# A change to a kernel

A Trainium2 kernel in raw Bass. Each change is traced through the code before it is run; then its result is given, and at the end why.

## The inputs

From the reference program:

~~~python
kernel_name = 'mk_adaln_d1_jaxref_r8_02c83b'
~~~

The reference program's inputs, by name, type and shape:

~~~text
L0_attn_x: float32 [2, 512, 512]
L0_attn_wq: float32 [512, 4096]
L0_attn_wk: float32 [512, 1024]
L0_attn_wv: float32 [512, 1024]
L0_attn_wo: float32 [4096, 512]
L0_ffn_w12: float32 [1024, 512]
L0_ffn_b12: float32 [1024]
L0_ffn_w3: float32 [512, 512]
L0_ffn_b3: float32 [512]
L0_c: float32 [2, 512]
L0_wmod: float32 [512, 3072]
~~~

## The kernel

This version passes the check below. Parts that the changes do not touch are left out, as marked.

~~~python
import concourse.bass as bass
from concourse import mybir
from contextlib import ExitStack
import numpy as np
B, T, HID = 2, 512, 512
H, KV, HD = 32, 8, 128
FF = 512
P = 128
TT = T // P
KC = HID // P
REP = H // KV
STEPS = B * REP
EPS = 1e-5
SCALE = 1.0 / float(np.sqrt(HD))
MASKED = -1.0e30
LOWEST = -3.0e38
ROW_W = [P * (i + 1) for i in range(TT)]
ROW_AT = [sum(ROW_W[:i]) for i in range(TT)]
ROWS = sum(ROW_W)
COL_W = [T - P * j for j in range(TT)]
COL_AT = {0: 0, 1: COL_W[0], 3: COL_W[0] + COL_W[1], 2: COL_W[0] + COL_W[1] + COL_W[3]}
T_BANKS = [(0, T), (T, 2 * T), (2 * T, ROWS)]
def adaln_block(nc, x, wq, wk, wv, wo, w12, b12, w3, b3, c, wmod, cos_t, sin_t, mask_t, ident_t, out):
    f32, f32r, i32 = mybir.dt.float32, mybir.dt.float32r, mybir.dt.int32
    ALU, ACT = mybir.AluOpType, mybir.ActivationFunctionType
    x_tiles = x.rearrange("b (i p) f -> p (b i) f", p=P)
    out_tiles = out.rearrange("b (i p) f -> p (b i) f", p=P)
    wq_v = wq.rearrange("(k p) n -> p k n", p=P)
# ... lines 29 to 31 left out
    wmod_v = wmod.rearrange("(k p) n -> p k n", p=P)
# ... lines 33 to 35 left out
    with st:
        def sb(name, shape, dt=f32):
            return st.enter_context(nc.sbuf_tensor(name, shape, dt))
        def sem(name):
            return st.enter_context(nc.semaphore(name))
        cos_sb = sb("cos_sb", [P, T])
        sin_sb = sb("sin_sb", [P, T])
        mask_sb = sb("mask_sb", [P, T])
        ident = sb("ident", [P, P])
        acc = sb("acc", [P, B * TT, HID])
        wq_raw = sb("wq_raw", [P, KC, REP * HD])
# ... lines 47 to 49 left out
        hT = [sb(f"hT_{s}", [P, KC, B * T], f32r) for s in ("hi", "lo")]
        wq_s = [sb(f"wq_{s}", [P, REP, KC, HD], f32r) for s in ("hi", "lo")]
        wk_s = [sb(f"wk_{s}", [P, KC, HD], f32r) for s in ("hi", "lo")]
        wv_s = [sb(f"wv_{s}", [P, KC, HD], f32r) for s in ("hi", "lo")]
        with nc.sbuf_tensor("wmod_a", [P, KC, 2 * HID], f32) as wmod_a:
            pass
        wo_s = [sb(f"wo_{s}", [P, REP, HID], f32r) for s in ("hi", "lo")]
        wmod_b = acc[:, :, :].rearrange("p (k a) n -> p k (a n)", k=KC)
        kT = [sb(f"kT_{s}", [P, B, T], f32r) for s in ("hi", "lo")]
        v_s = [sb(f"v_{s}", [P, B, TT, HD], f32r) for s in ("hi", "lo")]
        qT = [sb(f"qT_{s}", [P, 2, T], f32r) for s in ("hi", "lo")]
        attn = [sb(f"attn_{s}", [P, STEPS, T], f32r) for s in ("hi", "lo")]
        pT = [sb(f"pT_{s}", [P, ROWS], f32r) for s in ("hi", "lo")]
        probs = sb("probs", [P, 2, ROWS])
        q_tmp = sb("q_tmp", [P, 2, 2, T])
        k_tmp = sb("k_tmp", [P, 2, T])
# ... lines 66 to 69 left out
        mod = sb("mod", [P, 6 * KC, B])
        one_plus = sb("one_plus", [P, 2 * KC, B])
        gate_sign = sb("gate_sign", [P, 2 * KC, B])
        gate = sb("gate", [P, 2 * KC, B])
        b12T = sb("b12T", [P, 2 * FF // P])
        neg_b1 = sb("neg_b1", [P, FF // P])
        stats = sb("stats", [P, B * TT, 6])
# ... lines 77 to 86 left out
        def bank(name):
            return st.enter_context(nc.psum_tensor(name, [P, 512], f32))
        s_row1, s_row20, s_row3 = bank("s_row1"), bank("s_row20"), bank("s_row3")
        t_col0, t_col13 = bank("t_col0"), bank("t_col13")
        q_bank, x_bank, o_bank = bank("q_bank"), bank("x_bank"), bank("o_bank")
        s_out = [s_row20[:, ROW_W[2]:T], s_row1[:, 0:ROW_W[1]], s_row20[:, 0:ROW_W[2]], s_row3[:, :]]
        t_out = {0: t_col0[:, :], 1: t_col13[:, 0:COL_W[1]], 3: t_col13[:, COL_W[1]:T],
                 2: s_row1[:, T - COL_W[2]:T]}
        t_banks = [t_col0[:, :], t_col13[:, :], s_row1[:, T - COL_W[2]:T]]
        ln_banks = [[s_row1, s_row20, s_row3, t_col0], [t_col13, q_bank, o_bank, s_row1]]
        tables_in, x_in, c_in, wmod_in, wmod_b_in, b_in = (
            sem("tables_in"), [sem(f"x_in{b}") for b in range(B)], sem("c_in"), sem("wmod_in"),
            sem("wmod_b_in"), sem("b_in"))
        wq_in, wk_in, wv_in, wo_in = sem("wq_in"), sem("wk_in"), sem("wv_in"), sem("wo_in")
        wq_hi, wq_lo, wk_hi, wk_lo = sem("wq_hi"), sem("wq_lo"), sem("wk_hi"), sem("wk_lo")
        wv_hi, wv_lo, wo_hi, wo_lo = sem("wv_hi"), sem("wv_lo"), sem("wo_hi"), sem("wo_lo")
        dve_chain = sem("dve_chain")
        c_exped, c_ready, mod_made, mod_read, mod_ready = (
            sem("c_exped"), sem("c_ready"), sem("mod_made"), sem("mod_read"), sem("mod_ready"))
        stats_made, moments_ready, norm_ready = sem("stats_made"), sem("moments_ready"), sem("norm_ready")
        x_normed, x_turned, h_ready, h_hi, h_lo = (
            sem("x_normed"), sem("x_turned"), sem("h_ready"), sem("h_hi"), sem("h_lo"))
        k_proj, k_copied, k_cos, k_sin, k_sum, k_hi, k_lo = (
            sem("k_proj"), sem("k_copied"), sem("k_cos"), sem("k_sin"), sem("k_sum"), sem("k_hi"), sem("k_lo"))
        v_proj, v_copied, v_turned, v_hi, v_lo = (
# ... lines 112 to 143 left out
        gate_w = [[k_tmp[:, 0, :], k_tmp[:, 1, :]], [cos_sb[:, :], sin_sb[:, :]]]
        b3_w = vT[:, :]
        gate_b3_w = [mask_sb[:, :], vT[:, :]]
        PARTS = [(0, 0), (0, 1), (1, 0)]
        def need(eng, s, per, g, off):
            if isinstance(g, int):
                if per * g + off > 0:
                    eng.wait_ge(s, per * g + off)
            elif per + off > 0:
                eng.wait_ge(s, g * per + off)
            else:
                assert per * (KV - 2) + off <= 0
# ... lines 156 to 169 left out
        block = st.enter_context(nc.Block())
        @block.sync
        def _(sp):
            for b in range(B):
                sp.dma_start(acc[:, TT * b:TT * (b + 1), :], x_tiles[:, TT * b:TT * (b + 1), :]).then_inc(x_in[b], 16)
                if b == 0:
                    sp.dma_start(wmod_a[:, :, :], wmod_v[:, :, 0:2 * HID]).then_inc(wmod_in, 16)
            sp.dma_start(wk_raw[:, :, :], wk_v[:, :, 0:HD]).then_inc(wk_in, 16)
            sp.dma_start(wq_raw[:, :, :], wq_v[:, :, 0:REP * HD]).then_inc(wq_in, 16)
            sp.dma_start(wv_raw[:, :, :], wv_v[:, :, 0:HD]).then_inc(wv_in, 16)
            sp.wait_ge(x_turned, B * KC)
            sp.dma_start(wmod_b, wmod_v[:, :, 2 * HID:4 * HID]).then_inc(wmod_b_in, 16)
            sp.wait_ge(mod_made, 2)
            sp.dma_start(wmod_a[:, :, :], wmod_v[:, :, 4 * HID:6 * HID]).then_inc(wmod_in, 16)
            sp.dma_start(wo_raw[:, :, :], wo_v[:, 0:REP, :]).then_inc(wo_in, 16)
            def next_weights(g):
                need(sp, wk_lo, 1, g, 1)
                sp.dma_start(wk_raw[:, :, :], wk_v[:, :, bass.ds((g + 1) * HD, HD)]).then_inc(wk_in, 16)
                need(sp, wq_lo, REP, g, REP)
                sp.dma_start(wq_raw[:, :, :], wq_v[:, :, bass.ds((g + 1) * (REP * HD), REP * HD)]).then_inc(wq_in, 16)
                need(sp, wv_lo, 1, g, 1)
                sp.dma_start(wv_raw[:, :, :], wv_v[:, :, bass.ds((g + 1) * HD, HD)]).then_inc(wv_in, 16)
                need(sp, wo_lo, REP, g, REP)
                sp.dma_start(wo_raw[:, :, :], wo_v[:, bass.ds((g + 1) * REP, REP), :]).then_inc(wo_in, 16)
            next_weights(0)
            with sp.Fori(1, KV - 1) as g:
                next_weights(g)
            sp.wait_ge(wq_lo, REP * KV)
            sp.dma_start(wq_raw[:, :, :], w12_v[:, 0:4, :]).then_inc(w12_in[0], 16)
            sp.wait_ge(wk_lo, KV)
            sp.dma_start(x_ring[0], x_tiles[:, 0, :]).then_inc(xr_in[0], 16)
            sp.wait_ge(wv_lo, KV)
            sp.dma_start(x_ring[1], x_tiles[:, 1, :]).then_inc(xr_in[1], 16)
            sp.wait_ge(wo_lo, REP * KV)
            sp.dma_start(wo_raw[:, :, :], w12_v[:, 4:8, :]).then_inc(w12_in[1], 16)
            sp.wait_ge(v_turned, 2 * KV)
            sp.dma_start(b3_w, b3.rearrange("(a n) -> a n", a=1).to_broadcast([P, HID])).then_inc(b3_in, 16)
            for w in range(2, B * TT):
                sp.wait_ge(x1_made, w - 1)
                sp.dma_start(x_ring[w % 2], x_tiles[:, w, :]).then_inc(xr_in[w % 2], 16)
                if w == 3:
                    sp.wait_ge(f_turned, KC)
                    sp.dma_start(wq_raw[:, :, :], w3_v).then_inc(w3_in, 16)
            for w in range(B * TT):
                sp.wait_ge(y_made, w + 1)
                sp.dma_start(out_tiles[:, w, :], acc[:, w, :]).then_inc(y_stored, 16)
            sp.wait_ge(y_stored, 16 * B * TT)
        @block.tensor
        def _(pe):
            def product(dst, lhs, rhs, chunks):
                todo = [(cc, a, b) for cc in chunks for a, b in PARTS]
                for k, (cc, a, b) in enumerate(todo):
                    last = pe.matmul(dst, lhs(a, cc), rhs(b, cc), start=(k == 0), stop=(k == len(todo) - 1))
                return last
            def modulation(slab, first, count, dst):
                for m in range(count):
                    for k in range(KC):
                        last = pe.matmul(dst[:, 2 * (first + m):2 * (first + m) + 2], slab[:, k, m * P:(m + 1) * P],
                                         c_silu[:, k, :], start=(k == 0), stop=(k == KC - 1))
                last.then_inc(mod_made, 1)
            def project_k(g, b, m_off):
                need(pe, wk_lo, 1, g, m_off // 2 + 1)
                product(x_bank[:, :], lambda a, k: wk_s[a][:, k, :],
                        lambda a, k: hT[a][:, k, b * T:(b + 1) * T], range(KC)).then_inc(k_proj, 1)
            def project_v(g, b, m_off):
                need(pe, wv_lo, 1, g, m_off // 2 + 1)
                product(x_bank[:, :], lambda a, k: wv_s[a][:, k, :],
                        lambda a, k: hT[a][:, k, b * T:(b + 1) * T], range(KC)).then_inc(v_proj, 1)
            def turn_v(g, m_off):
                need(pe, v_copied, 2, g, m_off + 1)
                for i in range(TT):
                    last = pe.transpose(x_bank[:, i * P:(i + 1) * P], vT[:, i * P:(i + 1) * P], ident[:, :])
                last.then_inc(v_turned, 1)
            def project_q(g, j):
                ahead, b, h = head(j)
                need(pe, q_copied, STEPS, g, j)
                need(pe, wq_lo, REP, g, REP * ahead + h + 1)
                product(q_bank[:, :], lambda a, k: wq_s[a][:, h, k, :],
                        lambda a, k: hT[a][:, k, b * T:(b + 1) * T], range(KC)).then_inc(q_proj, 1)
# ... lines 249 to 296 left out
            def turn_f(u):
                if f_before[u] is not None:
                    pe.wait_ge(f_lo, f_before[u] + 1)
                src, rows = ((wq_raw, u), (wo_raw, u - KC), (wq_raw, u - 2 * KC))[u // KC]
                if u % KC == 0:
                    pe.wait_ge((*w12_in, w3_in)[u // KC], 16)
                for i in range(4):
                    last = pe.transpose(f_banks[u][:, i * P:(i + 1) * P], src[:, i, rows * P:(rows + 1) * P], ident[:, :])
                last.then_inc(f_turned, 1)
            def free_x_after_wo(g, w_off):
                need(pe, wo_added, STEPS, g, w_off)
            def group(g, first=False, last=False):
                for j in range(STEPS):
# ... lines 310 to 320 left out
                        turn_f(3)
                    if j == 0:
                        if first:
                            need(pe, v_lo, 2, g, 1)
                        else:
                            need(pe, v_lo, 2, g, 1)
                        project_k(g, 1, 1)
                    if j in (1, 2) and not first:
                        if j == 1:
                            need(pe, k_copied, 2, g, 2)
                        free_x_after_wo(g, STEPS * 0 - TT + 2 * (j - 1))
                        project_out(g, 1, 2 * (j - 1), x_bank[:, :], g_off=-1)
                    if first and j == 2:
                        need(pe, k_copied, 2, g, 2)
                        pe.wait_ge(wmod_b_in, 16)
                        modulation(wmod_b, 2 * KC, 2 * KC, x_bank)
                        pe.wait_ge(wmod_in, 32)
                        modulation(wmod_a, 4 * KC, 2 * KC, x_bank)
                    if j == 3:
                        if first:
                            pe.wait_ge(mod_read, 2)
                        else:
                            free_x_after_wo(g, 0)
                        project_v(g, 1, 1)
# ... lines 345 to 374 left out
                        turn_v(g, 2)
                    if last and j >= 6:
                        turn_f((1, 4)[j - 6])
            pe.wait_ge(tables_in, 64)
            pe.wait_ge(c_ready, 1)
            pe.wait_ge(wmod_in, 16)
            modulation(wmod_a, 0, KC, x_bank)
            modulation(wmod_a[:, :, HID:2 * HID], KC, KC, x_bank)
            for b in range(B):
                pe.wait_ge(x_normed, TT * (b + 1))
                for k in range(KC):
                    if b == 1 and k == KC - 1:
                        pe.wait_ge(h_ready, 1)
                    for i in range(TT):
                        last = pe.transpose(ln_banks[b][k][:, i * P:(i + 1) * P],
                                            acc[:, TT * b + i, k * P:(k + 1) * P], ident[:, :])
                    last.then_inc(x_turned, 1)
            pe.wait_ge(mod_read, 1)
            pe.wait_ge(h_lo, KC)
            project_k(0, 0, 0)
            pe.wait_ge(h_ready, B * KC)
            project_q(0, 0)
            pe.wait_ge(k_copied, 1)
            project_v(0, 0, 0)
            project_q(0, 1)
            turn_v(0, 0)
            pe.wait_ge(h_lo, B * KC)
            group(0, first=True)
            with pe.Fori(1, KV - 1) as g:
                group(g)
# ... lines 405 to 465 left out
        def _(dve):
            chain = [0]
            def link(ins):
                chain[0] += 1
                ins.then_inc(dve_chain, 1)
                dve.wait_ge(dve_chain, chain[0])
            def cosine_k(g, m_off):
                need(dve, k_copied, 2, g, m_off + 1)
                nc.vector.tensor_tensor(k_tmp[:, 0, :], k_tmp[:, 0, :], cos_sb[:, :], ALU.mult).then_inc(k_cos, 1)
            def cosine_q(g, j):
                need(dve, q_copied, STEPS, g, j + 1)
                part = q_tmp[:, j % 2, 0, :]
                nc.vector.tensor_tensor(part, part, cos_sb[:, :], ALU.mult).then_inc(q_cos, 1)
# ... lines 479 to 510 left out
            def v_low(g, b, m_off):
                need(dve, v_hi, 2, g, m_off + 1)
                nc.vector.tensor_tensor(v_flat[1][:, b, :], x_bank[:, :], v_flat[0][:, b, :].bitcast(f32),
                                        ALU.subtract).then_inc(v_lo, 1)
# ... lines 515 to 521 left out
            def group(g, first=False, last=False):
                for j in range(STEPS):
                    maxima(g, j)
                    if not (first and j == 0):
                        probs_low(g, j - 1)
                    normalise(g, j)
                    if last and j >= 6:
                        for u in ((0,), (2, 3))[j - 6]:
                            f_low(u)
                    if not (last and j + 2 >= STEPS):
                        cosine_q(g, j + 2)
                    if j in (1, 2) and not first:
                        add_out(g, TT + 2 * (j - 1), -TT + 2 * (j - 1))
                    if j in (5, 6):
                        add_out(g, 2 * (j - 5), 2 * (j - 5), first=first)
                    if j == 0:
                        cosine_k(g, 1)
                    if j == 4 and not last:
                        cosine_k(g, 2)
                    if first and j == 2:
                        dve.wait_ge(mod_made, 4)
                        nc.vector.tensor_copy(mod[:, 2 * KC:6 * KC, :].rearrange("p m b -> p (m b)"),
                                              x_bank[:, 4 * KC:12 * KC]).then_inc(mod_read, 1)
                        dve.wait_ge(mod_read, 2)
                        nc.vector.memset(acc[:, TT:2 * TT, :], 0.0)
                        nc.vector.tensor_scalar(one_plus[:, KC:2 * KC, :], mod[:, 4 * KC:5 * KC, :], 1.0, None, ALU.add)
                        for a, m in enumerate((2, 5)):
                            src = mod[:, m * KC:(m + 1) * KC, :]
                            sign = gate_sign[:, a * KC:(a + 1) * KC, :]
                            size = gate[:, a * KC:(a + 1) * KC, :]
                            link(nc.vector.tensor_scalar(sign, src, 0.0, 2.0, ALU.is_ge, ALU.mult))
                            link(nc.vector.tensor_scalar(sign, sign, -1.0, None, ALU.add))
                            link(nc.vector.tensor_tensor(size, src, sign, ALU.mult))
                            link(nc.vector.tensor_scalar(size, size, 0.25, None, ALU.max))
                            link(nc.vector.tensor_tensor(size, size, sign, ALU.mult))
                    if not (first and j == 0):
                        attn_low(g, j - 1)
                    if j in (1, 2) and not first:
                        add_out(g, TT + 2 * (j - 1) + 1, -TT + 2 * (j - 1) + 1)
                    if j in (5, 6):
                        add_out(g, 2 * (j - 5) + 1, 2 * (j - 5) + 1, first=first)
                    if j == 3:
                        v_low(g, 1, 1)
                    if j == 7 and not last:
                        v_low(g, 0, 2)
                    if last and j == 3:
                        dve.wait_ge(k_lo, 2 * KV)
                        for b in range(B):
                            spread_gate(0, b)
                    if last and j == 6:
                        f_low(1)
                        dve.wait_ge(q_sum, STEPS * KV)
                        for b in range(B):
                            spread_gate(1, b)
                        for w in range(2):
                            x1_stats(w)
                    if last and j == 7:
                        f_low(4)
# ... lines 580 to 585 left out
            def norm_scale(b, done):
                moments_of(b, done)
                w = slice(TT * b, TT * (b + 1))
                v, y, t = var_eps[:, w, :], rstd[:, w, :], newton[:, w, :]
                link(nc.vector.tensor_scalar(v, moments[:, w, 1:2], EPS, None, ALU.add))
                link(nc.vector.tensor_scalar(y.bitcast(i32), v.bitcast(i32), -0.5, float(0x5f3759df), ALU.mult, ALU.add))
                for _ in range(3):
                    link(nc.vector.tensor_tensor(t, y, y, ALU.mult))
                    link(nc.vector.scalar_tensor_tensor(out=t, in0=t, scalar=-0.5, in1=v, op0=ALU.mult, op1=ALU.mult))
                    link(nc.vector.scalar_tensor_tensor(out=y, in0=t, scalar=1.5, in1=y, op0=ALU.add, op1=ALU.mult))
                nc.vector.scalar_tensor_tensor(out=shift[:, w, :], in0=moments[:, w, 0:1], scalar=-1.0, in1=y,
                                               op0=ALU.mult, op1=ALU.mult).then_inc(norm_ready, 1)
# ... lines 598 to 604 left out
            def x1_stats(w):
                dve.wait_ge(x1_made, w + 1)
                nc.vector.bn_stats(stats[:, w, :], acc[:, w, :]).then_inc(stats_made, 1)
            dve.wait_ge(c_exped, 1)
            link(nc.vector.tensor_scalar(c_exp[:, :, :], c_exp[:, :, :], 1.0, None, ALU.add))
            link(nc.vector.reciprocal(c_silu[:, :, :], c_exp[:, :, :]))
            nc.vector.tensor_tensor(c_silu[:, :, :], c_silu[:, :, :], cT[:, :, :], ALU.mult).then_inc(c_ready, 1)
            def norm_x(b):
                dve.wait_ge(x_in[b], 16)
                for w in range(TT * b, TT * (b + 1)):
                    nc.vector.bn_stats(stats[:, w, :], acc[:, w, :]).then_inc(stats_made, 1)
                norm_scale(b, b + 1)
                for w in range(TT * b, TT * (b + 1)):
                    nc.vector.tensor_scalar(acc[:, w, :], acc[:, w, :], moments[:, w, 0:1], rstd[:, w, :],
                                            ALU.subtract, ALU.mult).then_inc(x_normed, 1)
            def modulate_x(b):
                for k in range(KC):
                    u = KC * b + k
                    dve.wait_ge(x_turned, u + 1)
                    if u >= 2:
                        dve.wait_ge(h_lo, u - 1)
                    nc.vector.tensor_scalar(k_tmp[:, u % 2, :], ln_banks[b][k][:, :], one_plus[:, k, b:b + 1],
                                            mod[:, k, b:b + 1], ALU.mult, ALU.add).then_inc(h_ready, 1)
            norm_x(0)
            norm_x(1)
            dve.wait_ge(mod_made, 2)
            nc.vector.tensor_copy(mod[:, 0:2 * KC, :].rearrange("p m b -> p (m b)"),
                                  x_bank[:, 0:4 * KC]).then_inc(mod_read, 1)
            dve.wait_ge(mod_read, 1)
            link(nc.vector.tensor_scalar(one_plus[:, 0:KC, :], mod[:, KC:2 * KC, :], 1.0, None, ALU.add))
            modulate_x(0)
            modulate_x(1)
            cosine_k(0, 0)
            cosine_q(0, 0)
            cosine_q(0, 1)
            v_low(0, 0, 0)
            group(0, first=True)
# ... lines 642 to 691 left out
        def _(act):
            def split_hi(dst, src, done):
                nc.scalar.activation(dst, src, ACT.Copy).then_inc(done, 1)
            def wq_high(g, h, g_off):
                need(act, wq_in, 16, g, 16 * (g_off + 1))
                need(act, q_proj, STEPS, g, STEPS * g_off - REP + h + 1)
                split_hi(wq_s[0][:, h, :, :], wq_raw[:, :, h * HD:(h + 1) * HD], wq_hi)
            def wk_high(g, g_off):
                need(act, wk_in, 16, g, 16 * (g_off + 1))
                need(act, k_proj, 2, g, 2 * g_off)
                split_hi(wk_s[0][:, :, :], wk_raw[:, :, :], wk_hi)
            def wv_high(g, g_off):
                need(act, wv_in, 16, g, 16 * (g_off + 1))
                need(act, v_proj, 2, g, 2 * g_off)
                split_hi(wv_s[0][:, :, :], wv_raw[:, :, :], wv_hi)
            def wo_high(g, r, first):
                need(act, wo_in, 16, g, 16)
                need(act, wo_made, STEPS, g, 0)
                if first:
                    act.wait_ge(mod_made, 4)
                split_hi(wo_s[0][:, r, :], wo_raw[:, r, :], wo_hi)
            def probs_high(g, j):
                need(act, attn_done, STEPS, g, j)
# ... lines 715 to 730 left out
            def q_copy(g, j):
                need(act, q_lo, STEPS, g, j - 1)
                need(act, q_proj, STEPS, g, j + 1)
                copy_turned(q_bank, q_tmp[:, j % 2, 0, :], q_tmp[:, j % 2, 1, :]).then_inc(q_copied, 1)
# ... lines 735 to 738 left out
            def q_high(g, j):
                need(act, scores_ready, 3 * STEPS, g, 3 * (j - 1))
                need(act, q_sum, STEPS, g, j + 1)
                split_hi(qT[0][:, j % 2, :], q_tmp[:, j % 2, 0, :], q_hi)
            def k_high(g, b, m_off):
                need(act, scores_ready, 3 * STEPS, g, 3 * REP * (m_off - 1))
                need(act, k_sum, 2, g, m_off + 1)
                split_hi(kT[0][:, b, :], k_tmp[:, 0, :], k_hi)
# ... lines 747 to 756 left out
                if j >= 0:
                    need(act, wo_made, STEPS, g, TT * (j // REP - 1))
                split_hi(attn[0][:, j % STEPS, :], o_bank[:, :], attn_hi)
            def f_high(u):
                act.wait_ge(f_turned, u + 1)
                split_hi(f_place(u)[0], f_banks[u][:, :], f_hi)
            def gate_copy(n, bank):
                act.wait_ge(gate_turned, n + 1)
                split_hi(gate_w[n // B][n % B], bank[:, :], gate_copied)
            def group(g, first=False, last=False):
                for j in range(STEPS):
                    if not (first and j == 0):
                        probs_high(g, j - 1)
                    exponents(g, j)
                    if not (last and j + 2 >= STEPS):
                        q_copy(g, j + 2)
                    if j == 1:
                        k_high(g, 1, 1)
                    if j == 5 and not last:
                        k_high(g, 0, 2)
                    if last and j == 4:
                        gate_copy(0, x_bank)
                    if last and j >= 6:
                        for u in ((0,), (2, 3))[j - 6]:
                            f_high(u)
                    if j == 0:
                        k_copy(g, 1)
                    if j == 4 and not last:
                        k_copy(g, 2)
                    if j == 3:
                        v_copy(g, 1)
                    if j == 7 and not last:
                        v_copy(g, 2)
                    if not (first and j == 0):
                        attn_high(g, j - 1)
                    if not (last and j + 2 >= STEPS):
                        q_high(g, j + 2)
                    if last and j == 4:
                        gate_copy(1, x_bank)
                    if last and j >= 6:
                        f_high((1, 4)[j - 6])
                    if j == 3:
                        v_high(g, 1, 1)
                    if j == 7 and not last:
                        v_high(g, 0, 2)
                    if j == 1 and not last:
                        wk_high(g, 1)
                    if j == 5 and not last:
                        wv_high(g, 1)
                    if j >= 4 and not last:
                        wq_high(g, j - 4, 1)
                    if j == 3:
                        for r in range(REP):
                            wo_high(g, r, first)
            act.dma_start(cT[:, :, 0], c[0, :].rearrange("(k p) -> p k", p=P), allow_slow_non_contiguous=True).then_inc(c_in, 16)
            act.dma_start(cT[:, :, 1], c[1, :].rearrange("(k p) -> p k", p=P), allow_slow_non_contiguous=True).then_inc(c_in, 16)
            for dst, src in ((ident, ident_t), (cos_sb, cos_t), (sin_sb, sin_t), (mask_sb, mask_t)):
                act.dma_start(dst[:, :], src).then_inc(tables_in, 16)
            act.dma_start(b12T[:, :], b12.rearrange("(m p) -> p m", p=P), allow_slow_non_contiguous=True).then_inc(b_in, 16)
            act.wait_ge(c_in, 32)
            nc.scalar.activation(c_exp[:, :, :], cT[:, :, :], ACT.Exp, scale=-1.0).then_inc(c_exped, 1)
            act.wait_ge(b_in, 16)
            nc.scalar.activation(neg_b1[:, :], b12T[:, 0:KC], ACT.Copy, scale=-1.0)
            wk_high(0, 0)
            for u in range(B * KC):
                if u == KC:
                    wq_high(0, 0, 0)
                b, k = u // KC, u % KC
                act.wait_ge(h_ready, u + 1)
                split_hi(hT[0][:, k, b * T:(b + 1) * T], k_tmp[:, u % 2, :], h_hi)
            wv_high(0, 0)
            for h in range(1, REP):
                wq_high(0, h, 0)
            act.wait_ge(h_lo, B * KC)
            k_copy(0, 0)
            q_copy(0, 0)
            v_copy(0, 0)
            k_high(0, 0, 0)
            q_copy(0, 1)
            q_high(0, 0)
            v_high(0, 0, 0)
            q_high(0, 1)
            group(0, first=True)
            with act.Fori(1, KV - 1) as g:
                group(g)
# ... lines 842 to 887 left out
        def _(pool):
            def split_lo(dst, src, hi, done):
                nc.gpsimd.tensor_tensor(dst, src, hi.bitcast(f32), ALU.subtract).then_inc(done, 1)
            def wq_low(g, h, g_off):
                need(pool, wq_hi, REP, g, REP * g_off + h + 1)
                split_lo(wq_s[1][:, h, :, :], wq_raw[:, :, h * HD:(h + 1) * HD], wq_s[0][:, h, :, :], wq_lo)
            def wk_low(g, g_off):
                need(pool, wk_hi, 1, g, g_off + 1)
                split_lo(wk_s[1][:, :, :], wk_raw[:, :, :], wk_s[0][:, :, :], wk_lo)
            def wv_low(g, g_off):
                need(pool, wv_hi, 1, g, g_off + 1)
                split_lo(wv_s[1][:, :, :], wv_raw[:, :, :], wv_s[0][:, :, :], wv_lo)
# ... lines 900 to 902 left out
            def q_turn(g, j):
                a, b = q_tmp[:, j % 2, 0, :], q_tmp[:, j % 2, 1, :]
                need(pool, q_copied, STEPS, g, j + 1)
                nc.gpsimd.tensor_tensor(b, b, sin_sb[:, :], ALU.mult).then_inc(q_sin, 1)
                need(pool, q_sin, STEPS, g, j + 1)
                need(pool, q_cos, STEPS, g, j + 1)
                nc.gpsimd.tensor_tensor(a, a, b, ALU.add).then_inc(q_sum, 1)
            def q_low(g, j):
                need(pool, q_hi, STEPS, g, j + 1)
                split_lo(qT[1][:, j % 2, :], q_tmp[:, j % 2, 0, :], qT[0][:, j % 2, :], q_lo)
            def k_turn(g, m_off):
# ... lines 914 to 917 left out
                need(pool, k_cos, 2, g, m_off + 1)
                nc.gpsimd.tensor_tensor(a, a, b, ALU.add).then_inc(k_sum, 1)
            def k_low(g, b, m_off):
                need(pool, k_hi, 2, g, m_off + 1)
                split_lo(kT[1][:, b, :], k_tmp[:, 0, :], kT[0][:, b, :], k_lo)
            def group(g, first=False, last=False):
                for j in range(STEPS):
                    if not (last and j + 2 >= STEPS):
                        q_turn(g, j + 2)
                    if j == 1:
                        k_low(g, 1, 1)
                    if j == 5 and not last:
                        k_low(g, 0, 2)
                    if j == 0:
                        k_turn(g, 1)
                    if j == 4 and not last:
                        k_turn(g, 2)
                    if not (last and j + 2 >= STEPS):
                        q_low(g, j + 2)
                    if last and j >= 6:
                        first_residual(2 * (j - 6))
                        first_residual(2 * (j - 6) + 1)
                    if j == 1 and not last:
                        wk_low(g, 1)
                    if j == 5 and not last:
                        wv_low(g, 1)
                    if j >= 4 and not last:
                        wq_low(g, j - 4, 1)
                    if j == 3:
                        for r in range(REP):
                            wo_low(g, r)
            def first_residual(w):
                pool.wait_ge(wo_added, STEPS * (KV - 1) + w + 1)
                pool.wait_ge(gate_copied, w // TT + 1)
                nc.gpsimd.tensor_tensor(acc[:, w, :], acc[:, w, :], gate_w[0][w // TT], ALU.mult).then_inc(x_gated, 1)
                pool.wait_ge(x_gated, w + 1)
                pool.wait_ge(xr_in[w % 2], 16 * (w // 2 + 1))
                nc.gpsimd.tensor_tensor(acc[:, w, :], acc[:, w, :], x_ring[w % 2], ALU.add).then_inc(x1_made, 1)
            wk_low(0, 0)
            for u in range(B * KC):
                if u == KC:
                    wq_low(0, 0, 0)
                b, k = u // KC, u % KC
                pool.wait_ge(h_hi, u + 1)
                at = slice(b * T, (b + 1) * T)
                split_lo(hT[1][:, k, at], k_tmp[:, u % 2, :], hT[0][:, k, at], h_lo)
            wv_low(0, 0)
            for h in range(1, REP):
                wq_low(0, h, 0)
            k_turn(0, 0)
            q_turn(0, 0)
            k_low(0, 0, 0)
            q_low(0, 0)
            q_turn(0, 1)
            q_low(0, 1)
            group(0, first=True)
            with pool.Fori(1, KV - 1) as g:
                group(g)
            group(KV - 1, last=True)
            def h2_low(u):
                pool.wait_ge(h2_hi, u + 1)
                place = REP * (u // KC) + u % KC
                split_lo(h2T[1][:, place, :], h2_tmp[u % 2], h2T[0][:, place, :], h2_lo)
# ... lines 981 to 1032 left out
_INS = ['L0_attn_x', 'L0_attn_wq', 'L0_attn_wk', 'L0_attn_wv', 'L0_attn_wo', 'L0_ffn_w12', 'L0_ffn_b12',
        'L0_ffn_w3', 'L0_ffn_b3', 'L0_c', 'L0_wmod']
def kernel(**inputs):
# ... lines 1036 to 1043 left out
    for name, a in given:
        arrays[f"in_{name}_dram"] = a
        args.append(nc.dram_tensor(f"in_{name}_dram", a.shape, mybir.dt.from_np(a.dtype), kind="ExternalInput").ap())
    args.append(nc.dram_tensor("out_dram", (B, T, HID), mybir.dt.float32, kind="ExternalOutput").ap())
# ... lines 1048 to 1051 left out
~~~

## The check

Each version is built for the chip and then run in the instruction-level simulator with its race detector on. The run must end, and the outputs must be finite and agree with the reference within bounds. A version can fail by a data race, a semaphore race, a deadlock, NaN or inf, wrong values, a read of memory that it has not written, or a refusal by the build. The simulator fills memory that was never written with NaN and refuses most reads of bytes that still belong to an earlier tile.

## Change 1, to the kernel above

~~~diff
--- before.py
+++ after.py
@@ -51,14 +51,14 @@
         wq_s = [sb(f"wq_{s}", [P, REP, KC, HD], f32r) for s in ("hi", "lo")]
         wk_s = [sb(f"wk_{s}", [P, KC, HD], f32r) for s in ("hi", "lo")]
         wv_s = [sb(f"wv_{s}", [P, KC, HD], f32r) for s in ("hi", "lo")]
-        with nc.sbuf_tensor("wmod_a", [P, KC, 2 * HID], f32) as wmod_a:
+        with nc.sbuf_tensor("wmod_sb", [P, 6, KC, HID], f32) as wmod_sb:
             pass
         wo_s = [sb(f"wo_{s}", [P, REP, HID], f32r) for s in ("hi", "lo")]
-        wmod_b = acc[:, :, :].rearrange("p (k a) n -> p k (a n)", k=KC)
+        attn = [sb(f"attn_{s}", [P, STEPS, T], f32r) for s in ("hi", "lo")]
+        wmod_blocks = [wmod_sb[:, (m + 2) % 6, :, :] for m in range(6)]
         kT = [sb(f"kT_{s}", [P, B, T], f32r) for s in ("hi", "lo")]
         v_s = [sb(f"v_{s}", [P, B, TT, HD], f32r) for s in ("hi", "lo")]
         qT = [sb(f"qT_{s}", [P, 2, T], f32r) for s in ("hi", "lo")]
-        attn = [sb(f"attn_{s}", [P, STEPS, T], f32r) for s in ("hi", "lo")]
         pT = [sb(f"pT_{s}", [P, ROWS], f32r) for s in ("hi", "lo")]
         probs = sb("probs", [P, 2, ROWS])
         q_tmp = sb("q_tmp", [P, 2, 2, T])
@@ -93,10 +93,9 @@
         t_out = {0: t_col0[:, :], 1: t_col13[:, 0:COL_W[1]], 3: t_col13[:, COL_W[1]:T],
                  2: s_row1[:, T - COL_W[2]:T]}
         t_banks = [t_col0[:, :], t_col13[:, :], s_row1[:, T - COL_W[2]:T]]
-        ln_banks = [[s_row1, s_row20, s_row3, t_col0], [t_col13, q_bank, o_bank, s_row1]]
-        tables_in, x_in, c_in, wmod_in, wmod_b_in, b_in = (
-            sem("tables_in"), [sem(f"x_in{b}") for b in range(B)], sem("c_in"), sem("wmod_in"),
-            sem("wmod_b_in"), sem("b_in"))
+        ln_banks = [[s_row1, s_row20, s_row3, t_col0], [t_col0, t_col13, t_col0, t_col13]]
+        ident_in, tables_in, c_in, b_in = sem("ident_in"), sem("tables_in"), sem("c_in"), sem("b_in")
+        x_in, wmod_in, wq0_in = [sem(f"x_in{i}") for i in range(3)], [sem(f"wmod_in{m}") for m in range(6)], sem("wq0_in")
         wq_in, wk_in, wv_in, wo_in = sem("wq_in"), sem("wk_in"), sem("wv_in"), sem("wo_in")
         wq_hi, wq_lo, wk_hi, wk_lo = sem("wq_hi"), sem("wq_lo"), sem("wk_hi"), sem("wk_lo")
         wv_hi, wv_lo, wo_hi, wo_lo = sem("wv_hi"), sem("wv_lo"), sem("wo_hi"), sem("wo_lo")
@@ -104,8 +103,8 @@
         c_exped, c_ready, mod_made, mod_read, mod_ready = (
             sem("c_exped"), sem("c_ready"), sem("mod_made"), sem("mod_read"), sem("mod_ready"))
         stats_made, moments_ready, norm_ready = sem("stats_made"), sem("moments_ready"), sem("norm_ready")
-        x_normed, x_turned, h_ready, h_hi, h_lo = (
-            sem("x_normed"), sem("x_turned"), sem("h_ready"), sem("h_hi"), sem("h_lo"))
+        x_normed, x_turned = sem("x_normed"), sem("x_turned")
+        h_ready, h_hi, h_lo = ([sem(f"h_{s}{b}") for b in range(B)] for s in ("ready", "hi", "lo"))
         k_proj, k_copied, k_cos, k_sin, k_sum, k_hi, k_lo = (
             sem("k_proj"), sem("k_copied"), sem("k_cos"), sem("k_sin"), sem("k_sum"), sem("k_hi"), sem("k_lo"))
         v_proj, v_copied, v_turned, v_hi, v_lo = (
@@ -144,6 +143,8 @@
         gate_w = [[k_tmp[:, 0, :], k_tmp[:, 1, :]], [cos_sb[:, :], sin_sb[:, :]]]
         b3_w = vT[:, :]
         gate_b3_w = [mask_sb[:, :], vT[:, :]]
+        p_flat = probs[:, :, :].rearrange("p s n -> p (s n)")
+        h_tmp = [[p_flat[:, k * T:(k + 1) * T] for k in range(KC)], [k_tmp[:, k % 2, :] for k in range(KC)]]
         PARTS = [(0, 0), (0, 1), (1, 0)]
         def need(eng, s, per, g, off):
             if isinstance(g, int):
@@ -170,17 +171,19 @@
         block = st.enter_context(nc.Block())
         @block.sync
         def _(sp):
-            for b in range(B):
-                sp.dma_start(acc[:, TT * b:TT * (b + 1), :], x_tiles[:, TT * b:TT * (b + 1), :]).then_inc(x_in[b], 16)
-                if b == 0:
-                    sp.dma_start(wmod_a[:, :, :], wmod_v[:, :, 0:2 * HID]).then_inc(wmod_in, 16)
+            for i in range(2):
+                sp.dma_start(acc[:, 2 * i:2 * i + 2, :], x_tiles[:, 2 * i:2 * i + 2, :]).then_inc(x_in[i], 16)
+            def load_wmod(m):
+                sp.dma_start(wmod_blocks[m], wmod_v[:, :, m * HID:(m + 1) * HID]).then_inc(wmod_in[m], 16)
+            load_wmod(0)
+            load_wmod(1)
             sp.dma_start(wk_raw[:, :, :], wk_v[:, :, 0:HD]).then_inc(wk_in, 16)
-            sp.dma_start(wq_raw[:, :, :], wq_v[:, :, 0:REP * HD]).then_inc(wq_in, 16)
+            sp.dma_start(wq_raw[:, :, 0:HD], wq_v[:, :, 0:HD]).then_inc(wq0_in, 16)
+            sp.dma_start(acc[:, TT:2 * TT, :], x_tiles[:, TT:2 * TT, :]).then_inc(x_in[2], 16)
             sp.dma_start(wv_raw[:, :, :], wv_v[:, :, 0:HD]).then_inc(wv_in, 16)
-            sp.wait_ge(x_turned, B * KC)
-            sp.dma_start(wmod_b, wmod_v[:, :, 2 * HID:4 * HID]).then_inc(wmod_b_in, 16)
-            sp.wait_ge(mod_made, 2)
-            sp.dma_start(wmod_a[:, :, :], wmod_v[:, :, 4 * HID:6 * HID]).then_inc(wmod_in, 16)
+            sp.dma_start(wq_raw[:, :, HD:REP * HD], wq_v[:, :, HD:REP * HD]).then_inc(wq_in, 16)
+            for m in range(2, 6):
+                load_wmod(m)
             sp.dma_start(wo_raw[:, :, :], wo_v[:, 0:REP, :]).then_inc(wo_in, 16)
             def next_weights(g):
                 need(sp, wk_lo, 1, g, 1)
@@ -216,21 +219,25 @@
             sp.wait_ge(y_stored, 16 * B * TT)
         @block.tensor
         def _(pe):
-            def product(dst, lhs, rhs, chunks):
+            def product(dst, lhs, rhs, chunks, chunk_ready=None):
                 todo = [(cc, a, b) for cc in chunks for a, b in PARTS]
                 for k, (cc, a, b) in enumerate(todo):
+                    if chunk_ready is not None and k % len(PARTS) == 0:
+                        pe.wait_ge(chunk_ready, cc + 1)
                     last = pe.matmul(dst, lhs(a, cc), rhs(b, cc), start=(k == 0), stop=(k == len(todo) - 1))
                 return last
-            def modulation(slab, first, count, dst):
-                for m in range(count):
+            def modulation(m, dst):
+                pe.wait_ge(wmod_in[m], 16)
+                for n in range(KC):
+                    at = 2 * (KC * m + n)
                     for k in range(KC):
-                        last = pe.matmul(dst[:, 2 * (first + m):2 * (first + m) + 2], slab[:, k, m * P:(m + 1) * P],
+                        last = pe.matmul(dst[:, at:at + 2], wmod_blocks[m][:, k, n * P:(n + 1) * P],
                                          c_silu[:, k, :], start=(k == 0), stop=(k == KC - 1))
                 last.then_inc(mod_made, 1)
-            def project_k(g, b, m_off):
+            def project_k(g, b, m_off, chunk_ready=None):
                 need(pe, wk_lo, 1, g, m_off // 2 + 1)
                 product(x_bank[:, :], lambda a, k: wk_s[a][:, k, :],
-                        lambda a, k: hT[a][:, k, b * T:(b + 1) * T], range(KC)).then_inc(k_proj, 1)
+                        lambda a, k: hT[a][:, k, b * T:(b + 1) * T], range(KC), chunk_ready).then_inc(k_proj, 1)
             def project_v(g, b, m_off):
                 need(pe, wv_lo, 1, g, m_off // 2 + 1)
                 product(x_bank[:, :], lambda a, k: wv_s[a][:, k, :],
@@ -321,21 +328,18 @@
                         turn_f(3)
                     if j == 0:
                         if first:
-                            need(pe, v_lo, 2, g, 1)
-                        else:
-                            need(pe, v_lo, 2, g, 1)
-                        project_k(g, 1, 1)
+                            turn_x(1, (2, 3))
+                        need(pe, v_lo, 2, g, 1)
+                        project_k(g, 1, 1, h_lo[1] if first else None)
                     if j in (1, 2) and not first:
                         if j == 1:
                             need(pe, k_copied, 2, g, 2)
                         free_x_after_wo(g, STEPS * 0 - TT + 2 * (j - 1))
                         project_out(g, 1, 2 * (j - 1), x_bank[:, :], g_off=-1)
-                    if first and j == 2:
+                    if first and j in (1, 2):
                         need(pe, k_copied, 2, g, 2)
-                        pe.wait_ge(wmod_b_in, 16)
-                        modulation(wmod_b, 2 * KC, 2 * KC, x_bank)
-                        pe.wait_ge(wmod_in, 32)
-                        modulation(wmod_a, 4 * KC, 2 * KC, x_bank)
+                        for m in (2 * j, 2 * j + 1):
+                            modulation(m, x_bank)
                     if j == 3:
                         if first:
                             pe.wait_ge(mod_read, 2)
@@ -375,30 +379,28 @@
                         turn_v(g, 2)
                     if last and j >= 6:
                         turn_f((1, 4)[j - 6])
-            pe.wait_ge(tables_in, 64)
-            pe.wait_ge(c_ready, 1)
-            pe.wait_ge(wmod_in, 16)
-            modulation(wmod_a, 0, KC, x_bank)
-            modulation(wmod_a[:, :, HID:2 * HID], KC, KC, x_bank)
-            for b in range(B):
-                pe.wait_ge(x_normed, TT * (b + 1))
-                for k in range(KC):
-                    if b == 1 and k == KC - 1:
-                        pe.wait_ge(h_ready, 1)
+            def turn_x(b, chunks):
+                for k in chunks:
+                    if b == 1:
+                        pe.wait_ge(h_ready[1 if k >= 2 else 0], k - 1 if k >= 2 else KC)
                     for i in range(TT):
                         last = pe.transpose(ln_banks[b][k][:, i * P:(i + 1) * P],
                                             acc[:, TT * b + i, k * P:(k + 1) * P], ident[:, :])
                     last.then_inc(x_turned, 1)
-            pe.wait_ge(mod_read, 1)
-            pe.wait_ge(h_lo, KC)
-            project_k(0, 0, 0)
-            pe.wait_ge(h_ready, B * KC)
+            pe.wait_ge(c_ready, 1)
+            modulation(0, o_bank)
+            pe.wait_ge(ident_in, 16)
+            pe.wait_ge(x_normed, TT)
+            turn_x(0, range(KC))
+            modulation(1, o_bank)
+            project_k(0, 0, 0, h_lo[0])
             project_q(0, 0)
             pe.wait_ge(k_copied, 1)
             project_v(0, 0, 0)
             project_q(0, 1)
             turn_v(0, 0)
-            pe.wait_ge(h_lo, B * KC)
+            pe.wait_ge(x_normed, B * TT)
+            turn_x(1, (0, 1))
             group(0, first=True)
             with pe.Fori(1, KV - 1) as g:
                 group(g)
@@ -539,7 +541,7 @@
                     if j == 4 and not last:
                         cosine_k(g, 2)
                     if first and j == 2:
-                        dve.wait_ge(mod_made, 4)
+                        dve.wait_ge(mod_made, 6)
                         nc.vector.tensor_copy(mod[:, 2 * KC:6 * KC, :].rearrange("p m b -> p (m b)"),
                                               x_bank[:, 4 * KC:12 * KC]).then_inc(mod_read, 1)
                         dve.wait_ge(mod_read, 2)
@@ -610,32 +612,32 @@
             link(nc.vector.reciprocal(c_silu[:, :, :], c_exp[:, :, :]))
             nc.vector.tensor_tensor(c_silu[:, :, :], c_silu[:, :, :], cT[:, :, :], ALU.mult).then_inc(c_ready, 1)
             def norm_x(b):
-                dve.wait_ge(x_in[b], 16)
-                for w in range(TT * b, TT * (b + 1)):
-                    nc.vector.bn_stats(stats[:, w, :], acc[:, w, :]).then_inc(stats_made, 1)
-                norm_scale(b, b + 1)
                 for w in range(TT * b, TT * (b + 1)):
                     nc.vector.tensor_scalar(acc[:, w, :], acc[:, w, :], moments[:, w, 0:1], rstd[:, w, :],
                                             ALU.subtract, ALU.mult).then_inc(x_normed, 1)
-            def modulate_x(b):
-                for k in range(KC):
-                    u = KC * b + k
-                    dve.wait_ge(x_turned, u + 1)
-                    if u >= 2:
-                        dve.wait_ge(h_lo, u - 1)
-                    nc.vector.tensor_scalar(k_tmp[:, u % 2, :], ln_banks[b][k][:, :], one_plus[:, k, b:b + 1],
-                                            mod[:, k, b:b + 1], ALU.mult, ALU.add).then_inc(h_ready, 1)
+            for w in range(TT):
+                if w % 2 == 0:
+                    dve.wait_ge(x_in[w // 2], 16)
+                nc.vector.bn_stats(stats[:, w, :], acc[:, w, :]).then_inc(stats_made, 1)
+            norm_scale(0, 1)
             norm_x(0)
+            dve.wait_ge(mod_made, 2)
+            link(nc.vector.tensor_copy(mod[:, 0:2 * KC, :].rearrange("p m b -> p (m b)"), o_bank[:, 0:4 * KC]))
+            nc.vector.tensor_scalar(one_plus[:, 0:KC, :], mod[:, KC:2 * KC, :], 1.0, None, ALU.add).then_inc(mod_ready, 1)
+            for k in range(KC):
+                dve.wait_ge(h_ready[0], k + 1)
+                nc.vector.tensor_copy(hT[0][:, k, 0:T], h_tmp[0][k]).then_inc(h_hi[0], 1)
+                dve.wait_ge(h_hi[0], k + 1)
+                nc.vector.tensor_tensor(hT[1][:, k, 0:T], h_tmp[0][k], hT[0][:, k, 0:T].bitcast(f32),
+                                        ALU.subtract).then_inc(h_lo[0], 1)
+            dve.wait_ge(tables_in, 48)
+            dve.wait_ge(x_in[2], 16)
+            for w in range(TT, 2 * TT):
+                nc.vector.bn_stats(stats[:, w, :], acc[:, w, :]).then_inc(stats_made, 1)
+            cosine_k(0, 0)
+            norm_scale(1, 2)
+            cosine_q(0, 0)
             norm_x(1)
-            dve.wait_ge(mod_made, 2)
-            nc.vector.tensor_copy(mod[:, 0:2 * KC, :].rearrange("p m b -> p (m b)"),
-                                  x_bank[:, 0:4 * KC]).then_inc(mod_read, 1)
-            dve.wait_ge(mod_read, 1)
-            link(nc.vector.tensor_scalar(one_plus[:, 0:KC, :], mod[:, KC:2 * KC, :], 1.0, None, ALU.add))
-            modulate_x(0)
-            modulate_x(1)
-            cosine_k(0, 0)
-            cosine_q(0, 0)
             cosine_q(0, 1)
             v_low(0, 0, 0)
             group(0, first=True)
@@ -708,7 +710,7 @@
                 need(act, wo_in, 16, g, 16)
                 need(act, wo_made, STEPS, g, 0)
                 if first:
-                    act.wait_ge(mod_made, 4)
+                    act.wait_ge(mod_made, 6)
                 split_hi(wo_s[0][:, r, :], wo_raw[:, r, :], wo_hi)
             def probs_high(g, j):
                 need(act, attn_done, STEPS, g, j)
@@ -757,6 +759,17 @@
                 if j >= 0:
                     need(act, wo_made, STEPS, g, TT * (j // REP - 1))
                 split_hi(attn[0][:, j % STEPS, :], o_bank[:, :], attn_hi)
+            def modulate_x(b, k):
+                act.wait_ge(x_turned, KC * b + k + 1)
+                if b == 1 and k >= 2:
+                    act.wait_ge(h_lo[1], k - 1)
+                if b == 1 and k == 0:
+                    act.wait_ge(k_lo, 1)
+                nc.scalar.activation(h_tmp[b][k], ln_banks[b][k][:, :], ACT.Identity, bias=mod[:, k, b:b + 1],
+                                     scale=one_plus[:, k, b:b + 1]).then_inc(h_ready[b], 1)
+                if b == 1:
+                    act.wait_ge(h_ready[1], k + 1)
+                    split_hi(hT[0][:, k, T:2 * T], h_tmp[1][k], h_hi[1])
             def f_high(u):
                 act.wait_ge(f_turned, u + 1)
                 split_hi(f_place(u)[0], f_banks[u][:, :], f_hi)
@@ -774,6 +787,9 @@
                         k_high(g, 1, 1)
                     if j == 5 and not last:
                         k_high(g, 0, 2)
+                    if first and j == 0:
+                        modulate_x(1, 2)
+                        modulate_x(1, 3)
                     if last and j == 4:
                         gate_copy(0, x_bank)
                     if last and j >= 6:
@@ -810,31 +826,33 @@
                             wo_high(g, r, first)
             act.dma_start(cT[:, :, 0], c[0, :].rearrange("(k p) -> p k", p=P), allow_slow_non_contiguous=True).then_inc(c_in, 16)
             act.dma_start(cT[:, :, 1], c[1, :].rearrange("(k p) -> p k", p=P), allow_slow_non_contiguous=True).then_inc(c_in, 16)
-            for dst, src in ((ident, ident_t), (cos_sb, cos_t), (sin_sb, sin_t), (mask_sb, mask_t)):
+            act.dma_start(ident[:, :], ident_t).then_inc(ident_in, 16)
+            act.dma_start(b12T[:, :], b12.rearrange("(m p) -> p m", p=P), allow_slow_non_contiguous=True).then_inc(b_in, 16)
+            for dst, src in ((cos_sb, cos_t), (sin_sb, sin_t), (mask_sb, mask_t)):
                 act.dma_start(dst[:, :], src).then_inc(tables_in, 16)
-            act.dma_start(b12T[:, :], b12.rearrange("(m p) -> p m", p=P), allow_slow_non_contiguous=True).then_inc(b_in, 16)
             act.wait_ge(c_in, 32)
             nc.scalar.activation(c_exp[:, :, :], cT[:, :, :], ACT.Exp, scale=-1.0).then_inc(c_exped, 1)
             act.wait_ge(b_in, 16)
             nc.scalar.activation(neg_b1[:, :], b12T[:, 0:KC], ACT.Copy, scale=-1.0)
             wk_high(0, 0)
-            for u in range(B * KC):
-                if u == KC:
-                    wq_high(0, 0, 0)
-                b, k = u // KC, u % KC
-                act.wait_ge(h_ready, u + 1)
-                split_hi(hT[0][:, k, b * T:(b + 1) * T], k_tmp[:, u % 2, :], h_hi)
+            act.wait_ge(wq0_in, 16)
+            split_hi(wq_s[0][:, 0, :, :], wq_raw[:, :, 0:HD], wq_hi)
+            act.wait_ge(mod_ready, 1)
+            for k in range(KC):
+                modulate_x(0, k)
             wv_high(0, 0)
-            for h in range(1, REP):
-                wq_high(0, h, 0)
-            act.wait_ge(h_lo, B * KC)
+            wq_high(0, 1, 0)
             k_copy(0, 0)
             q_copy(0, 0)
+            k_high(0, 0, 0)
+            wq_high(0, 2, 0)
+            q_high(0, 0)
             v_copy(0, 0)
-            k_high(0, 0, 0)
+            wq_high(0, 3, 0)
             q_copy(0, 1)
-            q_high(0, 0)
             v_high(0, 0, 0)
+            modulate_x(1, 0)
+            modulate_x(1, 1)
             q_high(0, 1)
             group(0, first=True)
             with act.Fori(1, KV - 1) as g:
@@ -922,6 +940,9 @@
                 split_lo(kT[1][:, b, :], k_tmp[:, 0, :], kT[0][:, b, :], k_lo)
             def group(g, first=False, last=False):
                 for j in range(STEPS):
+                    if first and j == 0:
+                        h_low(2)
+                        h_low(3)
                     if not (last and j + 2 >= STEPS):
                         q_turn(g, j + 2)
                     if j == 1:
@@ -953,22 +974,23 @@
                 pool.wait_ge(x_gated, w + 1)
                 pool.wait_ge(xr_in[w % 2], 16 * (w // 2 + 1))
                 nc.gpsimd.tensor_tensor(acc[:, w, :], acc[:, w, :], x_ring[w % 2], ALU.add).then_inc(x1_made, 1)
+            def h_low(k):
+                pool.wait_ge(h_hi[1], k + 1)
+                split_lo(hT[1][:, k, T:2 * T], h_tmp[1][k], hT[0][:, k, T:2 * T], h_lo[1])
             wk_low(0, 0)
-            for u in range(B * KC):
-                if u == KC:
-                    wq_low(0, 0, 0)
-                b, k = u // KC, u % KC
-                pool.wait_ge(h_hi, u + 1)
-                at = slice(b * T, (b + 1) * T)
-                split_lo(hT[1][:, k, at], k_tmp[:, u % 2, :], hT[0][:, k, at], h_lo)
+            wq_low(0, 0, 0)
             wv_low(0, 0)
-            for h in range(1, REP):
-                wq_low(0, h, 0)
+            wq_low(0, 1, 0)
+            pool.wait_ge(tables_in, 48)
             k_turn(0, 0)
             q_turn(0, 0)
             k_low(0, 0, 0)
             q_low(0, 0)
+            wq_low(0, 2, 0)
             q_turn(0, 1)
+            wq_low(0, 3, 0)
+            h_low(0)
+            h_low(1)
             q_low(0, 1)
             group(0, first=True)
             with pool.Fori(1, KV - 1) as g:
~~~

### Trace

1. The diff, in order.
- SBUF: `wmod_a` and `wmod_b` go. `wmod_sb` [P, 6, KC, HID] is opened and closed in front of `wo_s`, and `attn` moves to just behind `wo_s`. `wmod_blocks[m]` is slot (m+2)%6.
- Banks and semaphores: `ln_banks[1]` becomes t_col0, t_col13, t_col0, t_col13. New semaphores are `ident_in`, `wq0_in`, three `x_in`, six `wmod_in`, and `h_ready`/`h_hi`/`h_lo` as pairs.
- `h_tmp[0]` lies on `probs`, `h_tmp[1]` on `k_tmp`.
- sync: x in three loads, wq in two, wmod in six with no waits.
- tensor: `chunk_ready` in `product`, per-block `modulation`, `turn_x` split, first modulation into `o_bank`, `mod_read` wait removed from the prologue.
- vector, group: `mod_made` wait 4 becomes 6. Prologue: statistics, norms, first `mod` copy and hi/lo split for b=0 rewritten.
- scalar: `mod_made` 6 in `wo_high`, new `modulate_x`, reordered DMAs and prologue.
- gpsimd: `h_low`, reordered prologue.

2. Space and overlay. `wmod_sb` takes 6*4*512*4 = 49152 bytes per partition. `wo_s` takes 2*4*512*4 = 16384 and `attn` takes 2*8*512*4 = 32768, together 49152. The closed tensor's range is reused exactly, and the total does not grow. Slots 0 and 1 are `wo_s` hi and lo (m=4, 5), slots 2 and 3 are `attn` hi (m=0, 1), slots 4 and 5 are `attn` lo (m=2, 3).

3. Does a write to `wo_s` meet a pending read of blocks 4 and 5? `wo_high` at j=3 waits `act.wait_ge(mod_made, 6)`. Each `modulation` gives one increment: two in the prologue, two at j=1, two at j=2, so 6 means all blocks are read. Closed by that wait. `wo_low` is partly left out.

4. Do `attn` writes meet block 2 or 3? Block 2 is `attn[1]` steps 0 to 3, and `attn_low(0, 0)` runs at vector j=1. Modulations 2 and 3 are issued at tensor j=1. The call of `attend` and the body of `attn_low` are left out, so the order is not decided from print. Blocks 0 and 1 are read in the prologue, before any scores, so `attn_high` comes after them.

5. First modulation in `o_bank`. For m=0, `at` runs 0 to 6; for m=1, 8 to 14; the columns are 0:16. Vector waits `mod_made` 2 and copies `o_bank[:, 0:4 * KC]`, which is 0:16. Each start clears bits, not data, as the Trainium skill's PSUM page states, so earlier columns keep their values. The later `o_bank` write comes after `project_k(..., h_lo[0])`, which depends on `mod_ready` and so on the copy. Closed.

6. b=0 activations. `modulate_x(0, k)` waits `x_turned` k+1 and, once, `mod_ready` 1. It reads PSUM and writes `p_flat` columns up to 2048 of 2*1280 = 2560. Scale and bias are [P, 1] operands, legal on ScalarE. Vector waits `h_ready[0]` k+1, writes hi, waits `h_hi[0]` k+1, writes lo. Tensor consumes chunk cc after `h_lo[0]` cc+1. Counts 1 to 4 agree.

7. b=1 banks. `turn_x(1, (0, 1))` waits `h_ready[0]` 4, so t_col0 has been read for k=3. `turn_x(1, (2, 3))` waits `h_ready[1]` 1 and 2, so the same banks were read for k=0 and 1. `modulate_x(1, 0)` waits `k_lo` 1, so `k_tmp[:, 0]` is free; row 1 was read by `k_turn` before `k_sum`. For k=2 and 3 it waits `h_lo[1]` 1 and 2, which frees the `k_tmp` half. `project_k(0, 1, 1)` waits `h_lo[1]` up to 4, so `k_copy(0, 1)` cannot overwrite `k_tmp` early. Closed.

8. Loads. Tables: 3*16 = 48, awaited by vector and gpsimd. Identity: `ident_in` 16. Head 0 of wq: `wq0_in` 16; heads 1 to 3: `wq_in` 16. x: `x_in[0]` and `x_in[1]` for w=0 and 2, `x_in[2]` for the second half. These agree.

9. `x_bank` at j=1 and 2 of the first group. Modulations 2 to 5 put columns 16 to 47, and vector copies `x_bank[:, 4 * KC:12 * KC]`, 16:48, after `mod_made` 6. `k_copied` 2 precedes the first write. No printed line writes `x_bank` between them; part of the tensor group is left out.

10. `mod_read`. Which lines increment it? Before the change: the prologue copy with `.then_inc(mod_read, 1)`, then the copy at j=2 of the first group. That gave 1 and 2, which matched `dve.wait_ge(mod_read, 1)` in the prologue and `dve.wait_ge(mod_read, 2)` at j=2.
After the change the prologue copy is `link(nc.vector.tensor_copy(mod[:, 0:2 * KC, :]...))`. `link` increments `dve_chain`, not `mod_read`. The `one_plus` instruction increments `mod_ready`. Prologue contribution to `mod_read`: 0.
At j=2 the context lines stay: the copy of columns 16:48 with `.then_inc(mod_read, 1)` brings it to 1, and the next vector line is `dve.wait_ge(mod_read, 2)`.

11. Can something else supply the missing increment? The passing counts are fully explained by the two copies, and the left-out lines are unchanged. No printed line on any engine adds another. The tensor queue itself cannot pass `pe.wait_ge(mod_read, 2)` at j=3. Vector is held just behind its own copy, before the memset of `acc[:, TT:2 * TT, :]`, so no later vector instruction can release anyone. Scalar and gpsimd then run dry on products of tensor and vector. This does not depend on the schedule.

12. Could a fault be met before that? The prologue orders closed in steps 5 to 8. An open place is step 4, which rests on left-out lines and can occur only around j=1. It is possible at most, whereas the wait of step 10 is certain.

13. Forecast: the kernel builds, runs the prologue and first steps, and then vector waits for ever for `mod_read` 2 with the semaphore at 1, with tensor waiting for the same value at j=3. A hang is expected.

Verdict before the run: it deadlocks (chance of passing: 3 in 100).

### Result

The version deadlocked.

~~~text
DeadlockException: Deadlock detected!
simulate(): machine quiescent with 31 timeline(s) still parked — deadlock:
  core 0 I-2999: parked on SemWait { wait: SyncWait { sync_type: semaphore, id: 130, ant_name: Some("mod_read"), wait_mode: sem_ge_imm, wait_value: Some(2), wait_reg: None }, receive_overhead_ns: 7 }
  core 0 I-4184: parked on SemWait { wait: SyncWait { sync_type: semaphore, id: 168, ant_name: Some("pT_turned"), wait_mode: sem_ge_imm, wait_value: Some(9), wait_reg: None }, receive_overhead_ns: 8 }
[cut]
~~~

## Trying a fix

Steps 10 and 11 found this fault: I-2999 is parked on `mod_read` at 2, a count the rewritten prologue copy no longer feeds. The cut message's `pT_turned` 9 is likely downstream. Restoring the copy's increment keeps both printed waits valid, and any left-out one.

~~~diff
--- before.py
+++ after.py
@@ -623,5 +623,7 @@
             norm_x(0)
             dve.wait_ge(mod_made, 2)
-            link(nc.vector.tensor_copy(mod[:, 0:2 * KC, :].rearrange("p m b -> p (m b)"), o_bank[:, 0:4 * KC]))
+            nc.vector.tensor_copy(mod[:, 0:2 * KC, :].rearrange("p m b -> p (m b)"),
+                                  o_bank[:, 0:4 * KC]).then_inc(mod_read, 1)
+            dve.wait_ge(mod_read, 1)
             nc.vector.tensor_scalar(one_plus[:, 0:KC, :], mod[:, KC:2 * KC, :], 1.0, None, ALU.add).then_inc(mod_ready, 1)
             for k in range(KC):
~~~

The prologue copy brings `mod_read` to 1 and the copy at j=2 to 2, so both waits for 2 open. The new vector wait replaces the one in `link`, so `one_plus` still follows the finished copy. No space is added. The remaining risk is a fault after the hang, or an overlap of modulation blocks with `attn` through left-out lines; the run already got past much of the first group, so passing is likely. Chance of passing: 86 in 100.

The patched version passed the check.

The patched version passes the check, so the restored count opens both printed waits and no second fault shows; it was not run on a chip. The patch cures the fault. Vector still waits for the copy before `one_plus`, so no overlap is given up. Lowering the two printed waits would also suit the code shown. That left-out waits on `mod_read` stay valid is a guess: none is printed. The try was wrong that the stopped run had got past much of the first group: vector was held at j == 2 of its eight steps.

## Why change 1 failed

A wait opens only if the increments that have run and those that can still run together reach its value; this follows from the counts in the code. Before the change, the prologue copy and the copy at j == 2 each gave `mod_read` one increment, so a wait for 2 meant that both had completed. On a chip the same unsatisfiable wait would hang (not run); the Trainium skill's page on hangs names this cause.

The trace in hindsight. Step 10 decided it by counting the increments of `mod_read` against the wait. Step 11 leaned on left-out lines for the absence of another increment; the deadlock bears it out. Steps 4 and 9 left parts open for the same reason, and step 3 left `wo_low` open. The patched version keeps the `attn` overlay of step 4, and its run raised no race there; that settles the check but not a chip, which was not run.

To carry over. When a change removes an instruction's increment or moves it to another semaphore, recount every remaining wait on the old one, including waits on other engines and in context lines that the diff leaves alone.
